# A change to a kernel

A Trainium2 kernel in raw Bass. Each change is traced through the code before it is run; then its result is given, and at the end why.

## The inputs

From the reference program:

~~~python
kernel_name = 'mk_xattn_ffn_d1_seqx_r2_876ec2'
~~~

The reference program's inputs, by name, type and shape:

~~~text
x: float32 [4, 1024, 512]
ctx_1024: float32 [4, 2048, 512]
mask_BxS_bf1: bool [4, 1024]
L0_xattn_W_q: float32 [512, 512]
L0_xattn_W_k: float32 [512, 512]
L0_xattn_W_v: float32 [512, 512]
L0_xattn_W_o: float32 [512, 512]
L0_ffn_rhs: float32 [512, 512]
~~~

## The kernel

This version passes the check below. Parts that the changes do not touch are left out, as marked.

~~~python
import math
from contextlib import ExitStack
import concourse.bass as bass
from concourse import mybir
F32, F32R, BF16, U8, I32 = mybir.dt.float32, mybir.dt.float32r, mybir.dt.bfloat16, mybir.dt.uint8, mybir.dt.int32
ALU, ACT, AX = mybir.AluOpType, mybir.ActivationFunctionType, mybir.AxisListType
B, SQ, SK, D, H = 4, 1024, 2048, 512, 16
DH = D // H
G = 4
P = 128
KC = D // P
QB = 512
KT = SK // P
STEPS = 2 * KT
LAG = 2
RING = 4
CTX_HALF = 256
ROWS = 256
EPS = 1e-5
ROUND = 1.5 * 2 ** 23
CLIP = 50.0
SAFE_NORMS = 0.96 * CLIP * CLIP * DH
CREDIT = 1
BOTH = {
    0: [("load_orows",), ("load_xr", 0), ("load_raw", 0), ("load_x", 0)],
    2: [("split", 0)],
    3: [("O", 0, 0)], 4: [("O", 0, 1)],
    5: [("quant", 0), ("K", 0, 0)], 6: [("load_raw", 1), ("K", 0, 1)], 7: [("K", 0, 2)], 8: [("K", 0, 3)],
    9: [("N", 0, "k"), ("V", 0, 0, 0)], 10: [("V", 0, 0, 1), ("T", 0)], 11: [("V", 0, 1, 0), ("stats", 0)],
    12: [("V", 0, 1, 1), ("F", 0), ("apply", 0)], 13: [("split", 1), ("load_xr", 1)],
    14: [("O", 1, 0)], 15: [("O", 1, 1)],
    16: [("X", 0), ("K", 1, 0), ("quant", 1)], 17: [("load_x", 1), ("K", 1, 1)], 18: [("K", 1, 2)],
    19: [("K", 1, 3), ("stats", 1)], 20: [("N", 1, "k"), ("T", 1), ("V", 1, 0, 0), ("apply", 1)], 21: [("V", 1, 0, 1), ("X", 1)],
    22: [("F", 1), ("Q", 0)], 23: [("Q", 1)], 24: [("Q", 2)], 25: [("Q", 3)],
    26: [("N", 2, "q"), ("V", 1, 1, 0)], 27: [("V", 1, 1, 1)], 28: [("bound",)], 30: [("flag",)],
}
ALONE = {
    0: [("load_raw", 0), ("load_x", 0), ("split", 0), ("stats", 0)], 1: [("apply", 0), ("X", 0)],
# ... lines 39 to 42 left out
    18: [("N", 1, "k"), ("V", 1, 0, 0)], 19: [("V", 1, 0, 1), ("bound",)], 20: [("V", 1, 1, 0)], 21: [("V", 1, 1, 1), ("flag",)],
}
PIECES = "KVXQOTFN"
STAGE_C = ("O", "T", "F", "load_orows", "load_xr", "quant")
class Segment:
    def __init__(self, a, b, c, prev, more, batches, parts, direct=()):
        self.a, self.b, self.c = a, b, c
        self.prev = prev
        self.more = more
        self.batches, self.parts = batches, parts
        self.n = (batches[1] - batches[0]) * (parts[1] - parts[0])
        self.plan = BOTH if b else ALONE
        self.direct = direct
        self.added = [kt for kt in range(KT) if kt not in direct]
        self.adds = len(self.added) - 1
    def at(self, slot):
        return [p for p in self.plan.get(slot, []) if (self.c if p[0] in STAGE_C else self.a)]
    def pieces(self, slot):
        return [p for p in self.at(slot) if p[0] in PIECES]
    def tiles(self):
        out = []
        for slot in range(STEPS):
            for p in self.pieces(slot):
                if p[0] not in "VO" or p[-1] == 0:
                    out.append(p[:-1] if p[0] in "VO" else p)
        return out
    def nth(self, *tile):
        return self.tiles().index(tile) + 1
    def adds_to(self, kt):
        return max(self.added.index(kt), 1) if kt in self.added else None
DIRECT4, DIRECT7 = (3, 7, 11, 15), (2, 4, 6, 9, 11, 13, 15)
SEGMENTS = [
    Segment(1, 0, 0, 0, 0, (-1, 0), (0, 4)),
    Segment(1, 1, 0, 0, 1, (0, 1), (0, 1), DIRECT4),
    Segment(1, 1, 0, 1, 1, (0, 1), (1, 4), DIRECT4),
    Segment(1, 1, 1, 1, 1, (1, 3), (0, 4), DIRECT4),
    Segment(0, 1, 1, 1, 1, (3, 4), (0, 3), DIRECT4),
    Segment(0, 1, 1, 1, 0, (3, 4), (3, 4), DIRECT4),
    Segment(0, 0, 0, 1, 0, (4, 5), (0, 1), DIRECT4),
]
COUNTS = {
    "x_loaded": (32, 0, 0), "raw_loaded": (32, 0, 0), "orows_loaded": (0, 0, 32), "xr_loaded": (0, 0, 32),
    "k_loaded0": (0, 64, 0), "k_loaded1": (0, 64, 0), "k_loaded2": (0, 64, 0), "k_loaded3": (0, 64, 0),
    "v_loaded0": (0, 16, 0), "v_loaded1": (0, 16, 0), "v_loaded2": (0, 16, 0), "v_loaded3": (0, 16, 0),
# ... lines 87 to 91 left out
    "scores_full": (0, 64, 0), "step_summed": (0, 32, 0), "acc_summed": (0, 2, 0),
    "tile_full": (21, 0, 6),
    "squared": (12, 0, 0),
    "exp_done": (0, 64, 0), "hi_done": (14, 0, 0), "v_copied": (4, 0, 0), "qT_copied": (0, 0, 2),
    "denoms_copied": (0, 2, 0), "sums_copied": (0, 2, 0),
    "norms_read": (3, 0, 0), "bound_ready": (1, 0, 0), "flag_ready": (1, 0, 0),
    "probs_ready": (0, 32, 0), "add_done": (0, 2 * (KT - 1 - len(DIRECT4)), 0), "lo_done": (14, 0, 0), "recips_ready": (0, 2, 0),
    "dve_chain": (7, 0, 14), "var_ready": (2, 0, 2), "xn_ready": (2, 0, 0),
    "x1_done": (0, 0, 2), "rounded": (0, 0, 2), "q8_ready": (0, 0, 2), "y_scaled": (0, 0, 2),
    "ctx_hi_done": (2, 0, 0), "ctx_split": (2, 0, 0), "rstd_ready": (2, 0, 2), "y_added": (0, 0, 2),
    "attn_normed": (0, 4, 0), "attn_split": (0, 2, 0),
}
class Counter:
    def __init__(self, sems, s, it):
        self.sems, self.it, self.s = sems, it, s
        self.seg = SEGMENTS[s] if s < len(SEGMENTS) else None
    def per(self, name, seg):
        a, b, c = COUNTS[name]
        return a * seg.a + b * seg.b + c * seg.c
    def wait_alone(self, eng, name, k):
        self.wait(eng, name, k)
        eng.sem_inc(self.sems["waits_alone"], 1)
    def wait(self, eng, name, k):
        base = CREDIT + sum(self.per(name, g) * g.n for g in SEGMENTS[:self.s]) + k
        if self.seg is None or self.seg.n == 1:
            if base >= 1:
                eng.wait_ge(self.sems[name], base)
            return
        per = self.per(name, self.seg)
        assert base >= 1, (name, k, self.s)
        eng.wait_ge(self.sems[name], self.it * per + base if per else base)
def program(nc, x, ctxT, mask, wqT, wkT, wvT, woT, rhsT, out):
    es = ExitStack()
    with es:
        def sb(name, shape, dt=F32):
            return es.enter_context(nc.sbuf_tensor(name, shape, dt))
        def pb(name, shape, dt=F32):
            return es.enter_context(nc.psum_tensor(name, shape, dt))
        def sem(name):
            return es.enter_context(nc.semaphore(name))
        k_parts = nc.dram_tensor("k_parts", (B * G, 2, P, SK), F32).ap()
        q_parts = nc.dram_tensor("q_parts", (B * G, 2, P, SQ), F32).ap()
        v_parts = nc.dram_tensor("v_parts", (B * G, P, KT, P), F32).ap()
        o_parts = nc.dram_tensor("o_parts", (B * G, 2, P, SQ), F32).ap()
        recip_row = nc.dram_tensor("recip_row", (G, QB), F32).ap()
# ... lines 137 to 142 left out
        ones = sb("ones", [P, DH])
# ... lines 144 to 146 left out
        minus_half = sb("minus_half", [P, 1])
# ... lines 148 to 151 left out
        acc = sb("acc", [P, G, QB])
        raw = sb("raw", [P, KC, CTX_HALF])
        ctx_hi = sb("ctx_hi", [P, KC, CTX_HALF], F32R)
        ctx_lo = sb("ctx_lo", [P, KC, CTX_HALF], F32R)
# ... lines 156 to 158 left out
        row_hi = sb("row_hi", [P, KC, ROWS], F32R)
        row_lo = sb("row_lo", [P, KC, ROWS], F32R)
        x_in = sb("x_in", [P, D])
        xr = sb("xr", [P, D])
        normed = sb("normed", [P, D])
        q8 = sb("q8", [P, D], BF16)
        qT = sb("qT", [P, KC, P], BF16)
        stats = sb("stats", [P, 6])
        mean_var = sb("mean_var", [P, 2])
        var_eps = sb("var_eps", [P, 1])
        rstd = sb("rstd", [P, 1])
        amax = sb("amax", [P, 1])
        row_scale = sb("row_scale", [P, 1])
        inv_scale = sb("inv_scale", [P, 1])
# ... lines 173 to 193 left out
        dsum = pb("dsum", [P, QB])
        tile = pb("tile", [P, 2, QB])
        names = list(COUNTS)
        sems = {n: sem(n) for n in names}
# ... lines 198 to 203 left out
        NCONST = 6
        def runs(eng, body):
            for s, seg in enumerate(SEGMENTS):
                if seg.n == 1:
                    body(seg, Counter(sems, s, 0), 0)
                else:
                    with eng.Fori(0, seg.n) as it:
                        body(seg, Counter(sems, s, it), it)
        TAIL = SQ // P
# ... lines 213 to 225 left out
        def last_rows_sync(sp):
            for n in ("step_summed", "add_done"):
                t_start.wait_alone(sp, n, 0)
            for half in range(2):
                sp.dma_start(t_x[:, half * 4:half * 4 + 4, :], x[first_tile + half * 4:first_tile + half * 4 + 4, :, :].rearrange("t p d -> p t d")) \
                    .then_inc(ts["x_loaded"], 16)
            t_start.wait_alone(sp, "o_stored", 0)
            t_start.wait_alone(sp, "tile_full", 0)
            for c in range(G):
                if c >= 2:
                    sp.wait_ge(ts["o_full"], 2 * (c - 1))
                for part in range(2):
                    sp.dma_start(t_rows[c % 2][part][:, :, :].bitcast(F32),
                                 o_parts[(B - 1) * G:B * G, part, :, c * ROWS:(c + 1) * ROWS].rearrange("g p t -> p g t")) \
                        .then_inc(ts[f"rows_loaded{c}"], 16)
            for t in range(TAIL):
                sp.wait_ge(ts["y_added"], t + 1)
                sp.dma_start(out[first_tile + t, :, :], t_n[:, t, :]).then_inc(ts["y_stored"], 16)
            sp.wait_ge(ts["y_stored"], 16 * TAIL)
            t_start.wait_alone(sp, "y_stored", 0)
# ... lines 246 to 248 left out
            def project(t):
                if t % 2 == 0:
                    pe.wait_ge(ts[f"rows_loaded{t // 2}"], 32)
                if t >= 4:
                    pe.wait_ge(ts["x1_done"], t - 3)
                hi, lo = t_rows[t // 2 % 2]
                rows = slice(t % 2 * P, (t % 2 + 1) * P)
                three_passes(scores[:, t % 4, :], (lambda kc: hi[:, kc, rows], lambda kc: lo[:, kc, rows]),
                             (lambda kc: w_hi["o"][:, kc, :], lambda kc: w_lo["o"][:, kc, :]), None).then_inc(ts["o_full"], 1)
            def transpose(t):
                pe.wait_ge(ts["q8_ready"], t + 1)
                if t >= 2:
                    pe.wait_ge(ts["qT_copied"], t - 1)
                for kc in range(KC):
                    last = nc.tensor.transpose(tile[:, t % 2, 0:QB // 2].bitcast(BF16)[:, kc * P:(kc + 1) * P],
                                               t_q8[:, t, kc * P:(kc + 1) * P], ident_bf[:, :])
                last.then_inc(ts["t_full"], 1)
            def feed_forward(t):
                pe.wait_ge(ts["qT_copied"], t + 1)
                if t >= 2:
                    pe.wait_ge(ts["y_scaled"], t - 1)
                for kc in range(KC):
                    last = nc.tensor.matmul((wsum, dsum)[t % 2][:, :], t_qT[:, t, kc, :], rhs_q[:, kc, :],
                                            start=(kc == 0), stop=(kc == KC - 1))
                last.then_inc(ts["f_full"], 1)
# ... lines 274 to 280 left out
            def apply(t):
                act.wait_ge(ts["shifted"], t + 1)
                nc.scalar.activation(t_n[:, t, :], t_x[:, t, :], ACT.Identity, bias=t_var[:, t:t + 1], scale=t_rstd[:, t:t + 1]) \
                    .then_inc(ts["applied"], 1)
            def whole(t):
                act.wait_ge(ts["rounded"], t + 1)
                nc.scalar.activation(t_q8[:, t, :], t_n[:, t, :], ACT.Copy, bias=-ROUND).then_inc(ts["q8_ready"], 1)
            def copy(t):
                act.wait_ge(ts["t_full"], t + 1)
                nc.scalar.copy(t_qT[:, t, :, :], tile[:, t % 2, 0:QB // 2].bitcast(BF16).rearrange("p (k t) -> p k t", k=KC)) \
                    .then_inc(ts["qT_copied"], 1)
# ... lines 292 to 297 left out
            def link(ins):
                nonlocal chain
                chain += 1
                ins.then_inc(ts["chain"], 1)
                dve.wait_ge(ts["chain"], chain)
            def residual(t):
                dve.wait_ge(ts["x_loaded"], 32)
                dve.wait_ge(ts["o_full"], t + 1)
                nc.vector.scalar_tensor_tensor(t_x[:, t, :], scores[:, t % 4, :], mask_f[:, first_tile + t:first_tile + t + 1],
                                               t_x[:, t, :], ALU.mult, ALU.add).then_inc(ts["x1_done"], 1)
                dve.wait_ge(ts["x1_done"], t + 1)
                link(nc.vector.bn_stats(t_stats[:, t, :], t_x[:, t, :]))
                link(nc.vector.bn_aggr(t_mean_var[:, t, :], t_stats[:, t, :]))
                nc.vector.tensor_scalar(t_var[:, t:t + 1], t_mean_var[:, t, 1:2], EPS, None, ALU.add).then_inc(ts["var_ready"], 1)
            def shift(t):
                dve.wait_ge(ts["rstd_ready"], t + 1)
                nc.vector.tensor_scalar(t_var[:, t:t + 1], t_rstd[:, t:t + 1], t_mean_var[:, t, 0:1], -1.0, ALU.mult, ALU.mult) \
                    .then_inc(ts["shifted"], 1)
            def quantise(t):
                dve.wait_ge(ts["applied"], t + 1)
                link(nc.vector.tensor_reduce(t_amax[:, t:t + 1], t_n[:, t, :], AX.X, ALU.max, apply_absolute_value=True))
                link(nc.vector.tensor_scalar(t_scale[:, t:t + 1], t_amax[:, t:t + 1], 1e-12, 1.0 / 127.0, ALU.max, ALU.mult))
                link(nc.vector.reciprocal(t_inv[:, t:t + 1], t_scale[:, t:t + 1]))
                nc.vector.tensor_scalar(t_n[:, t, :], t_n[:, t, :], t_inv[:, t:t + 1], ROUND, ALU.mult, ALU.add).then_inc(ts["rounded"], 1)
            def scale(t):
                dve.wait_ge(ts["f_full"], t + 1)
                nc.vector.scalar_tensor_tensor(t_n[:, t, :], (wsum, dsum)[t % 2][:, :], t_scale[:, t:t + 1], rhs_scale[:, :],
                                               ALU.mult, ALU.mult).then_inc(ts["y_scaled"], 1)
# ... lines 326 to 333 left out
        def last_rows_gpsimd(pool):
            def power(t):
                pool.wait_ge(ts["var_ready"], t + 1)
                nc.gpsimd.tensor_tensor(t_rstd[:, t:t + 1], t_var[:, t:t + 1], minus_half[:, :], ALU.pow).then_inc(ts["rstd_ready"], 1)
            def add(t):
                pool.wait_ge(ts["y_scaled"], t + 1)
                nc.gpsimd.tensor_tensor(t_n[:, t, :], t_n[:, t, :], t_x[:, t, :], ALU.add).then_inc(ts["y_added"], 1)
            for t in range(TAIL + 2):
                if t < TAIL:
                    power(t)
                if t >= 2:
                    add(t - 2)
        @block.sync
        def _(sp):
# ... lines 348 to 354 left out
            def load_k(c, j, quarter):
                src = k_parts[bass.ds(j, 1), :, :, quarter * 4 * P:(quarter + 1) * 4 * P]
                for part in range(2):
                    for twice in range(2):
                        at = 64 * twice + 32 * part
                        sp.dma_start(k_stack[at:at + DH, quarter, :, :].bitcast(F32),
                                     src[:, part].rearrange("o (h d) t -> d (o h) t", d=DH)).then_inc(sems[f"k_loaded{quarter}"], 16)
            def load_v(j, quarter):
                sp.dma_start(v_sb[:, 4 * quarter:4 * quarter + 4, :],
                             v_parts[bass.ds(j, 1), :, 4 * quarter:4 * quarter + 4, :].rearrange("o p t n -> p (o t) n")) \
                    .then_inc(sems[f"v_loaded{quarter}"], 16)
            def load_q(j, qb):
                src = q_parts[bass.ds(j, 1), :, :, qb * QB:(qb + 1) * QB]
                for r in range(4):
                    sp.dma_start(q_stack[DH * r:DH * r + DH, qb, :, :].bitcast(F32),
                                 src[:, r // 2].rearrange("o (h d) t -> d (o h) t", d=DH)).then_inc(sems[f"q_loaded{qb}"], 16)
            def iteration(seg, ct, b, c):
                j = b * G + c
                seen_hi = seen = stage = 0
                n_tile = {"V": 0}
                for slot in range(STEPS):
                    for p in seg.at(slot):
                        kind, t = p[0], p[-1]
                        if kind == "load_orows":
                            ct.wait_alone(sp, "tile_full", 0)
                            ct.wait_alone(sp, "o_stored", -32)
                            for part, dst in ((0, row_hi), (1, row_lo)):
                                sp.dma_start(dst[:, :, :].bitcast(F32),
                                             o_parts[bass.ds((b - 1) * G, G), part, :, bass.ds(c * ROWS, ROWS)].rearrange("g p t -> p g t")) \
                                    .then_inc(sems["orows_loaded"], 16)
                        elif kind == "load_xr":
                            ct.wait_alone(sp, "y_added", t)
                            sp.dma_start(xr[:, :], x[bass.ds((j - G) * 2 + t, 1), :, :].rearrange("o p d -> p (o d)")) \
                                .then_inc(sems["xr_loaded"], 16)
# ... lines 389 to 396 left out
                            ct.wait_alone(sp, "tile_full", seg.nth("X", 0) if t else 0)
# ... lines 398 to 438 left out
                                    .then_inc(sems["o_stored"], 16)
# ... lines 440 to 455 left out
                            n_tile["V"] += 1
                            ct.wait_alone(sp, "v_copied", n_tile["V"])
# ... lines 458 to 463 left out
            for s, seg in enumerate(SEGMENTS):
                if s == 1:
                    first = Counter(sems, s, 0)
                    for n in ("hi_stored0", "hi_stored1", "lo_stored0", "lo_stored1", "v_stored"):
                        first.wait_alone(sp, n, 0)
                    for quarter in range(3):
                        load_k(first, 0, quarter)
                        if quarter == 0:
                            load_q(0, 0)
                        load_v(0, quarter)
                (b0, b1), (c0, c1) = seg.batches, seg.parts
                if seg.n == 1:
                    iteration(seg, Counter(sems, s, 0), b0, c0)
                elif b1 - b0 == 1:
                    with sp.Fori(c0, c1) as c:
                        iteration(seg, Counter(sems, s, c - c0 if c0 else c), b0, c)
                else:
                    with sp.Fori(b0, b1) as b:
                        with sp.Fori(c0, c1) as c:
                            iteration(seg, Counter(sems, s, (b - b0) * G + c), b, c)
            last_rows_sync(sp)
        @block.tensor
        def _(pe):
# ... lines 487 to 502 left out
            def three_passes(dst, stat, mov, half):
                (sh, sl), (mh, ml) = stat, mov
                todo = [(kc, s, m) for kc in range(KC) for s, m in ((sh, mh), (sl, mh), (sh, ml))]
                lo, hi = {None: (0, len(todo)), 0: (0, len(todo) // 2), 1: (len(todo) // 2, len(todo))}[half]
                for n in range(lo, hi):
                    kc, s, m = todo[n]
                    last = nc.tensor.matmul(dst, s(kc), m(kc), start=(n == 0), stop=(n == len(todo) - 1))
                return last
            def body(seg, ct, it):
# ... lines 512 to 535 left out
                def scores_of(n):
                    qb, kt = divmod(n, KT)
                    if kt == 0:
                        ct.wait(pe, f"q_loaded{qb}", 64)
                    if qb == 0 and kt % 4 == 0:
                        ct.wait(pe, f"k_loaded{kt // 4}", 64)
                    for pair in range(2):
                        ct.wait(pe, "exp_done", 2 * n + pair - 1)
                        for h in (2 * pair, 2 * pair + 1):
                            last = nc.tensor.matmul(scores[:, h, :], k_stack[:, kt // 4, h, (kt % 4) * P:(kt % 4 + 1) * P],
                                                    q_stack[:, qb, h, :], start=True, stop=True)
                        last.then_inc(sems["scores_full"], 1)
                def sums_of(n):
# ... lines 549 to 551 left out
                    if qb == 0 and kt % 4 == 0:
                        ct.wait(pe, f"v_loaded{kt // 4}", 16)
                    ct.wait(pe, "probs_ready", n + 1)
                    for h in range(G):
                        last = nc.tensor.matmul(wsum[DH * h:DH * h + DH, :], v_sb[:, kt, DH * h:DH * h + DH],
                                                probs[:, n % RING, h, :], start=(kt == 0), stop=(kt == KT - 1))
                    if kt in seg.direct:
                        for h in range(G):
                            last = nc.tensor.matmul(dsum[DH * h:DH * h + DH, :], ones[:, :], probs[:, n % RING, h, :],
                                                    start=(kt == seg.direct[0]), stop=(kt == KT - 1))
                    last.then_inc(sems["step_summed"], 1)
                    if kt == seg.added[-1]:
                        ct.wait(pe, "add_done", seg.adds * (2 * (n // STEPS) + qb + 1))
                        for h in range(G):
                            last = nc.tensor.matmul(dsum[DH * h:DH * h + DH, :], ones[:, :], acc[:, h, :], start=False, stop=False)
                        last.then_inc(sems["acc_summed"], 1)
                for slot in range(STEPS):
                    if seg.b:
# ... lines 570 to 631 left out
                            last.then_inc(sems["tile_full"], 1)
# ... lines 633 to 637 left out
        def _(act):
# ... lines 639 to 644 left out
            def body(seg, ct, it):
                full = hi = v = t = stage = 0
                for slot in range(STEPS):
                    if seg.b:
                        kt = slot % KT
                        for pair in range(2):
                            ct.wait(act, "scores_full", 2 * slot + pair + 1)
                            if pair == 0 and (seg.prev or slot >= RING):
                                old = slot - RING
                                ct.wait(act, "step_summed", old + 1)
                                oq, ok = divmod(old % STEPS, KT)
                                if ok in seg.added:
                                    ct.wait(act, "add_done", seg.adds * (2 * (old // STEPS) + oq) + seg.adds_to(ok))
                            nc.scalar.activation(probs[:, slot % RING, 2 * pair:2 * pair + 2, :], scores[:, 2 * pair:2 * pair + 2, :],
                                                 ACT.Exp, scale=1.0 / math.sqrt(DH)).then_inc(sems["exp_done"], 1)
                    for p in seg.at(slot):
                        kind = p[0]
                        if kind == "split":
                            hf = p[1]
                            ct.wait(act, "raw_loaded", 16 * (hf + 1))
                            ct.wait(act, "tile_full", seg.nth("V", 0, 1) if hf else 0)
                            nc.scalar.copy(ctx_hi[:, :, :], raw[:, :, :]).then_inc(sems["ctx_hi_done"], 1)
                        if kind == "quant":
                            ct.wait(act, "rounded", p[1] + 1)
                            nc.scalar.activation(q8[:, :], normed[:, :], ACT.Copy, bias=-ROUND).then_inc(sems["q8_ready"], 1)
                        if kind not in PIECES or kind in "VO" and p[-1] == 0:
                            continue
                        full += 1
                        bank = (full - 1) % 2
                        if kind in "KXQVT":
                            ct.wait(act, "tile_full", full)
                        if kind in "KQ":
                            s, u = stage % 2, stage // 2
                            ct.wait(act, f"hi_stored{s}", 16 * u)
                            ct.wait(act, "lo_done", hi)
                            ct.wait(act, "v_stored", 16 * v)
                            nc.scalar.activation(squares[:, p[-1], :], tile[:, bank, 0:ROWS], ACT.Square).then_inc(sems["squared"], 1)
                            nc.scalar.copy(stage_hi[:, s, :], tile[:, bank, 0:ROWS]).then_inc(sems["hi_done"], 1)
                            stage += 1
                            hi += 1
                        elif kind == "X":
                            ct.wait(act, "tile_full", seg.nth("O", 1) if seg.c else 0)
                            nc.scalar.copy(row_hi[:, :, p[1] * P:(p[1] + 1) * P],
                                           tile[:, bank, :].rearrange("p (k t) -> p k t", k=KC)).then_inc(sems["hi_done"], 1)
                            hi += 1
                        elif kind == "V":
                            ct.wait(act, "v_stored", 16 * v)
                            nc.scalar.copy(v_stage[:, :], tile[:, bank, :]).then_inc(sems["v_copied"], 1)
                            v += 1
                        elif kind == "T":
                            nc.scalar.copy(qT[:, :, :], tile[:, bank, 0:QB // 2].bitcast(BF16).rearrange("p (k t) -> p k t", k=KC)) \
                                .then_inc(sems["qT_copied"], 1)
                    for first, k, on in ((0, 0, seg.prev), (KT, 1, seg.b)):
                        if on and slot == first + 1:
                            ct.wait(act, "step_summed", KT * k)
                            ct.wait(act, "attn_normed", 2 * (k - 1))
                            nc.scalar.copy(denoms[:, :], dsum[:, :]).then_inc(sems["denoms_copied"], 1)
                            ct.wait(act, "o_stored", 32 * (k - 1))
                            nc.scalar.copy(sums[:, :], wsum[:, :]).then_inc(sems["sums_copied"], 1)
            runs(act, body)
            last_rows_scalar(act)
        @block.vector
        def _(dve):
            chain = [0]
            def link(ins):
                chain[0] += 1
                ins.then_inc(rhs_chain, 1)
                dve.wait_ge(rhs_chain, chain[0])
# ... lines 713 to 739 left out
            def iteration(seg, ct, it, clip):
                links = adds = full = lo = stage = var = 0
                i_c = it + sum(g.n for g in SEGMENTS[:ct.s] if g.c)
                def link2(ins):
                    nonlocal links
                    links += 1
                    ins.then_inc(sems["dve_chain"], 1)
                    ct.wait(dve, "dve_chain", links)
                def layer_stats(src):
                    nonlocal var
                    link2(nc.vector.bn_stats(stats[:, :], src))
                    dve.sem_inc(sems["waits_alone"], 1)
                    link2(nc.vector.bn_aggr(mean_var[:, :], stats[:, :]))
                    ct.wait(dve, "rstd_ready", var)
                    nc.vector.tensor_scalar(var_eps[:, :], mean_var[:, 1:2], EPS, None, ALU.add).then_inc(sems["var_ready"], 1)
                    var += 1
                lo_exp, hi_exp = math.exp(-CLIP), math.exp(CLIP)
                def row_work(p):
                    nonlocal full, stage, lo
                    kind, t = p[0], p[1] if len(p) > 1 else 0
                    if kind == "split" and not seg.b:
                        ct.wait(dve, "ctx_hi_done", t + 1)
                        nc.vector.tensor_tensor(ctx_lo[:, :, :], raw[:, :, :], ctx_hi[:, :, :].bitcast(F32), ALU.subtract) \
                            .then_inc(sems["ctx_split"], 1)
                    elif kind == "stats":
                        ct.wait(dve, "x_loaded", 16 * (t + 1))
                        layer_stats(x_in[:, :])
                    elif kind == "apply":
                        ct.wait(dve, "rstd_ready", var)
                        nc.vector.tensor_scalar(x_in[:, :], x_in[:, :], mean_var[:, 0:1], rstd[:, 0:1], ALU.subtract, ALU.mult) \
                            .then_inc(sems["xn_ready"], 1)
                    elif kind == "bound":
                        nc.vector.tensor_scalar(safe[:, :], norms[:, 0:1], norms[:, 1:2], SAFE_NORMS, ALU.mult, ALU.is_le) \
# ... lines 773 to 776 left out
                    elif kind == "quant":
                        ct.wait(dve, "rstd_ready", var)
                        ct.wait(dve, "y_stored", 16 * t)
                        link2(nc.vector.tensor_scalar(normed[:, :], xr[:, :], mean_var[:, 0:1], rstd[:, 0:1], ALU.subtract, ALU.mult))
                        link2(nc.vector.tensor_reduce(amax[:, :], normed[:, :], AX.X, ALU.max, apply_absolute_value=True))
                        link2(nc.vector.tensor_scalar(row_scale[:, :], amax[:, :], 1e-12, 1.0 / 127.0, ALU.max, ALU.mult))
                        link2(nc.vector.reciprocal(inv_scale[:, :], row_scale[:, :]))
# ... lines 784 to 794 left out
                            .then_inc(sems["lo_done"], 1)
# ... lines 796 to 801 left out
                                                row_hi[:, :, cols].bitcast(F32), ALU.subtract).then_inc(sems["lo_done"], 1)
                        lo += 1
                    elif kind == "O":
                        link2(nc.vector.tensor_copy(mask_cur[:, :], mask_f[:, bass.ds(i_c * 2 + t, 1)]))
                        ct.wait(dve, "tile_full", full)
                        ct.wait(dve, "xr_loaded", 16 * (t + 1))
                        nc.vector.scalar_tensor_tensor(xr[:, :], tile[:, bank, :], mask_cur[:, 0:1], xr[:, :], ALU.mult, ALU.add) \
                            .then_inc(sems["x1_done"], 1)
                        ct.wait(dve, "x1_done", t + 1)
                        layer_stats(xr[:, :])
                    elif kind == "N":
                        ct.wait(dve, "tile_full", full)
                        nc.vector.tensor_reduce(norm[:, :], tile[0:H, bank, 0:ROWS], AX.X, ALU.max).then_inc(sems["norms_read"], 1)
                        ct.wait(dve, "norms_read", t + 1 if seg.b else (1, 3, 2)[t])
                        col = slice(0, 1) if p[2] == "k" else slice(1, 2)
                        link2(nc.vector.tensor_tensor(norms[:, col], norms[:, col], norm[:, :], ALU.max))
                    elif kind == "F":
                        ct.wait(dve, "tile_full", full)
                        nc.vector.scalar_tensor_tensor(normed[:, :], tile[:, bank, :], row_scale[:, 0:1], rhs_scale[:, :], ALU.mult, ALU.mult) \
                            .then_inc(sems["y_scaled"], 1)
# ... lines 822 to 829 left out
                                .then_inc(sems["probs_ready"], 1)
                        else:
                            dve.sem_inc(sems["probs_ready"], 1)
# ... lines 833 to 841 left out
                            nc.vector.tensor_tensor(acc[:, :, :], other, probs[:, slot % RING, :, :], ALU.add).then_inc(sems["add_done"], 1)
# ... lines 843 to 846 left out
                            nc.vector.reciprocal(recip_c[:, :], den_c[:, :]).then_inc(sems["recips_ready"], 1)
# ... lines 848 to 852 left out
            def body(seg, ct, it):
                if not seg.b:
                    iteration(seg, ct, it, False)
                    return
                ct.wait_alone(dve, "flag_ready", 0)
                is_safe = dve.value_load(all_safe[0:1, 0:1], min_val=0, max_val=1)
                with dve.If(is_safe == 0):
                    iteration(seg, ct, it, True)
                with dve.Else():
                    iteration(seg, ct, it, False)
# ... lines 863 to 865 left out
        def _(pool):
            nc.gpsimd.memset(ident[:, :], 0.0).then_inc(const_made, 1)
            nc.gpsimd.memset(ident_bf[:, :], 0.0).then_inc(const_made, 1)
            pool.wait_ge(const_made, 5)
            nc.gpsimd.affine_select(out=ident[:, :], in_=ident[:, :], compare_op=ALU.not_equal, fill=1.0,
                                    base=0, pattern=[[-1, P]], channel_multiplier=1)
            nc.gpsimd.affine_select(out=ident_bf[:, :], in_=ident_bf[:, :], compare_op=ALU.not_equal, fill=1.0,
                                    base=0, pattern=[[-1, P]], channel_multiplier=1).then_inc(const_made, 1)
            def body(seg, ct, it):
                var = 0
                def split_ctx(hf):
                    ct.wait(pool, "ctx_hi_done", hf + 1)
                    nc.gpsimd.tensor_tensor(ctx_lo[:, :, :], raw[:, :, :], ctx_hi[:, :, :].bitcast(F32), ALU.subtract) \
                        .then_inc(sems["ctx_split"], 1)
                def power():
                    nonlocal var
                    var += 1
                    ct.wait(pool, "var_ready", var)
                    nc.gpsimd.tensor_tensor(rstd[:, :], var_eps[:, :], minus_half[:, :], ALU.pow).then_inc(sems["rstd_ready"], 1)
                def normalise(k):
                    ct.wait(pool, "recips_loaded", 16 * k)
                    ct.wait(pool, "sums_copied", k)
                    nc.gpsimd.tensor_tensor(o_hi[:, :], sums[:, :], denoms[:, :], ALU.mult).then_inc(sems["attn_normed"], 1)
                    nc.gpsimd.tensor_tensor(sums[:, :], sums[:, :], denoms[:, :], ALU.mult).then_inc(sems["attn_normed"], 1)
                    ct.wait(pool, "attn_normed", 2 * k)
                    nc.gpsimd.tensor_tensor(sums[:, :], sums[:, :], o_hi[:, :].bitcast(F32), ALU.subtract).then_inc(sems["attn_split"], 1)
                for slot in range(STEPS):
                    for p in seg.at(slot):
                        if p[0] == "split" and seg.b:
                            split_ctx(p[1])
                        if p[0] == "stats" or p[0] == "O" and p[2] == 1:
                            power()
                        if p[0] == "F":
                            ct.wait(pool, "y_scaled", p[1] + 1)
                            nc.gpsimd.tensor_tensor(normed[:, :], normed[:, :], xr[:, :], ALU.add).then_inc(sems["y_added"], 1)
                    for first, k, on in ((0, 0, seg.prev), (KT, 1, seg.b)):
                        if on and slot == first + 8:
                            normalise(k)
            runs(pool, body)
            last_rows_gpsimd(pool)
def kernel(**inputs):
# ... lines 907 to 909 left out
    def chunks(w):
        return np.ascontiguousarray(w.reshape(KC, P, D).transpose(1, 0, 2))
# ... lines 912 to 921 left out
    args = {n: nc.dram_tensor(n, a.shape, mybir.dt.from_np(a.dtype), kind="ExternalInput").ap() for n, a in arrays.items()}
    y = nc.dram_tensor("y", (B * SQ // P, P, D), F32, kind="ExternalOutput").ap()
# ... lines 924 to 927 left out
~~~

## The check

Each version is built for the chip and then run in the instruction-level simulator with its race detector on. The run must end, and the outputs must be finite and agree with the reference within bounds. A version can fail by a data race, a semaphore race, a deadlock, NaN or inf, wrong values, a read of memory that it has not written, or a refusal by the build. The simulator fills memory that was never written with NaN and refuses most reads of bytes that still belong to an earlier tile.

## Change 1, to the kernel above

~~~diff
--- before.py
+++ after.py
@@ -22,17 +22,17 @@
 SAFE_NORMS = 0.96 * CLIP * CLIP * DH
 CREDIT = 1
 BOTH = {
-    0: [("load_orows",), ("load_xr", 0), ("load_raw", 0), ("load_x", 0)],
-    2: [("split", 0)],
-    3: [("O", 0, 0)], 4: [("O", 0, 1)],
-    5: [("quant", 0), ("K", 0, 0)], 6: [("load_raw", 1), ("K", 0, 1)], 7: [("K", 0, 2)], 8: [("K", 0, 3)],
-    9: [("N", 0, "k"), ("V", 0, 0, 0)], 10: [("V", 0, 0, 1), ("T", 0)], 11: [("V", 0, 1, 0), ("stats", 0)],
-    12: [("V", 0, 1, 1), ("F", 0), ("apply", 0)], 13: [("split", 1), ("load_xr", 1)],
-    14: [("O", 1, 0)], 15: [("O", 1, 1)],
-    16: [("X", 0), ("K", 1, 0), ("quant", 1)], 17: [("load_x", 1), ("K", 1, 1)], 18: [("K", 1, 2)],
-    19: [("K", 1, 3), ("stats", 1)], 20: [("N", 1, "k"), ("T", 1), ("V", 1, 0, 0), ("apply", 1)], 21: [("V", 1, 0, 1), ("X", 1)],
-    22: [("F", 1), ("Q", 0)], 23: [("Q", 1)], 24: [("Q", 2)], 25: [("Q", 3)],
-    26: [("N", 2, "q"), ("V", 1, 1, 0)], 27: [("V", 1, 1, 1)], 28: [("bound",)], 30: [("flag",)],
+    0: [("load_xr", 0), ("load_raw", 0), ("load_x", 0), ("O", 0, 0)], 1: [("O", 0, 1)],
+    2: [("split", 0)], 3: [("quant", 0)],
+    4: [("load_raw", 1), ("K", 0, 0)], 5: [("whole", 0), ("K", 0, 1)], 6: [("K", 0, 2)], 7: [("T", 0), ("K", 0, 3)],
+    8: [("N", 0, "k"), ("V", 0, 0, 0)], 9: [("V", 0, 0, 1), ("F", 0), ("stats", 0)], 10: [("V", 0, 1, 0), ("apply", 0)],
+    11: [("V", 0, 1, 1), ("X", 0)],
+    12: [("split", 1), ("load_xr", 1), ("load_x", 1)],
+    13: [("O", 1, 0)], 14: [("O", 1, 1), ("stats", 1)],
+    15: [("K", 1, 0), ("apply", 1)], 16: [("K", 1, 1), ("quant", 1)], 17: [("K", 1, 2), ("X", 1)], 18: [("K", 1, 3), ("whole", 1)],
+    19: [("N", 1, "k"), ("Q", 0)], 20: [("T", 1), ("Q", 1)], 21: [("Q", 2)], 22: [("F", 1), ("Q", 3)],
+    23: [("N", 2, "q"), ("V", 1, 0, 0)], 24: [("V", 1, 0, 1)], 25: [("V", 1, 1, 0)], 26: [("V", 1, 1, 1)],
+    27: [("bound",)], 28: [("next_orows",)], 29: [("flag",)],
 }
 ALONE = {
     0: [("load_raw", 0), ("load_x", 0), ("split", 0), ("stats", 0)], 1: [("apply", 0), ("X", 0)],
@@ -43,7 +43,8 @@
     18: [("N", 1, "k"), ("V", 1, 0, 0)], 19: [("V", 1, 0, 1), ("bound",)], 20: [("V", 1, 1, 0)], 21: [("V", 1, 1, 1), ("flag",)],
 }
 PIECES = "KVXQOTFN"
-STAGE_C = ("O", "T", "F", "load_orows", "load_xr", "quant")
+STAGE_C = ("O", "T", "F", "next_orows", "load_xr", "quant", "whole")
+DIRECT = (4, 8)
 class Segment:
     def __init__(self, a, b, c, prev, more, batches, parts, direct=()):
         self.a, self.b, self.c = a, b, c
@@ -52,6 +53,7 @@
         self.batches, self.parts = batches, parts
         self.n = (batches[1] - batches[0]) * (parts[1] - parts[0])
         self.plan = BOTH if b else ALONE
+        assert all(kt < KT - RING for kt in direct)
         self.direct = direct
         self.added = [kt for kt in range(KT) if kt not in direct]
         self.adds = len(self.added) - 1
@@ -70,15 +72,14 @@
         return self.tiles().index(tile) + 1
     def adds_to(self, kt):
         return max(self.added.index(kt), 1) if kt in self.added else None
-DIRECT4, DIRECT7 = (3, 7, 11, 15), (2, 4, 6, 9, 11, 13, 15)
 SEGMENTS = [
     Segment(1, 0, 0, 0, 0, (-1, 0), (0, 4)),
-    Segment(1, 1, 0, 0, 1, (0, 1), (0, 1), DIRECT4),
-    Segment(1, 1, 0, 1, 1, (0, 1), (1, 4), DIRECT4),
-    Segment(1, 1, 1, 1, 1, (1, 3), (0, 4), DIRECT4),
-    Segment(0, 1, 1, 1, 1, (3, 4), (0, 3), DIRECT4),
-    Segment(0, 1, 1, 1, 0, (3, 4), (3, 4), DIRECT4),
-    Segment(0, 0, 0, 1, 0, (4, 5), (0, 1), DIRECT4),
+    Segment(1, 1, 0, 0, 1, (0, 1), (0, 1)),
+    Segment(1, 1, 0, 1, 1, (0, 1), (1, 4)),
+    Segment(1, 1, 1, 1, 1, (1, 3), (0, 4)),
+    Segment(0, 1, 1, 1, 1, (3, 4), (0, 3), DIRECT),
+    Segment(0, 1, 1, 1, 0, (3, 4), (3, 4), DIRECT),
+    Segment(0, 0, 0, 1, 0, (4, 5), (0, 1)),
 ]
 COUNTS = {
     "x_loaded": (32, 0, 0), "raw_loaded": (32, 0, 0), "orows_loaded": (0, 0, 32), "xr_loaded": (0, 0, 32),
@@ -92,13 +93,13 @@
     "scores_full": (0, 64, 0), "step_summed": (0, 32, 0), "acc_summed": (0, 2, 0),
     "tile_full": (21, 0, 6),
     "squared": (12, 0, 0),
-    "exp_done": (0, 64, 0), "hi_done": (14, 0, 0), "v_copied": (4, 0, 0), "qT_copied": (0, 0, 2),
+    "exp_done": (0, 64, 0), "ctx_hi_done": (2, 0, 0), "hi_done": (14, 0, 0), "v_copied": (4, 0, 0), "qT_copied": (0, 0, 2),
     "denoms_copied": (0, 2, 0), "sums_copied": (0, 2, 0),
     "norms_read": (3, 0, 0), "bound_ready": (1, 0, 0), "flag_ready": (1, 0, 0),
-    "probs_ready": (0, 32, 0), "add_done": (0, 2 * (KT - 1 - len(DIRECT4)), 0), "lo_done": (14, 0, 0), "recips_ready": (0, 2, 0),
+    "probs_ready": (0, 32, 0), "add_done": (0, None, 0), "ctx_split": (2, 0, 0), "lo_done": (14, 0, 0), "recips_ready": (0, 2, 0),
     "dve_chain": (7, 0, 14), "var_ready": (2, 0, 2), "xn_ready": (2, 0, 0),
     "x1_done": (0, 0, 2), "rounded": (0, 0, 2), "q8_ready": (0, 0, 2), "y_scaled": (0, 0, 2),
-    "ctx_hi_done": (2, 0, 0), "ctx_split": (2, 0, 0), "rstd_ready": (2, 0, 2), "y_added": (0, 0, 2),
+    "rstd_ready": (2, 0, 2), "y_added": (0, 0, 2),
     "attn_normed": (0, 4, 0), "attn_split": (0, 2, 0),
 }
 class Counter:
@@ -107,6 +108,8 @@
         self.seg = SEGMENTS[s] if s < len(SEGMENTS) else None
     def per(self, name, seg):
         a, b, c = COUNTS[name]
+        if name == "add_done":
+            b = 2 * seg.adds
         return a * seg.a + b * seg.b + c * seg.c
     def wait_alone(self, eng, name, k):
         self.wait(eng, name, k)
@@ -368,6 +371,11 @@
                 for r in range(4):
                     sp.dma_start(q_stack[DH * r:DH * r + DH, qb, :, :].bitcast(F32),
                                  src[:, r // 2].rearrange("o (h d) t -> d (o h) t", d=DH)).then_inc(sems[f"q_loaded{qb}"], 16)
+            def load_orows(ct, b, c):
+                for part, dst in ((0, row_hi), (1, row_lo)):
+                    sp.dma_start(dst[:, :, :].bitcast(F32),
+                                 o_parts[bass.ds((b - 1) * G, G), part, :, bass.ds(c * ROWS, ROWS)].rearrange("g p t -> p g t")) \
+                        .then_inc(sems["orows_loaded"], 16)
             def iteration(seg, ct, b, c):
                 j = b * G + c
                 seen_hi = seen = stage = 0
@@ -375,13 +383,10 @@
                 for slot in range(STEPS):
                     for p in seg.at(slot):
                         kind, t = p[0], p[-1]
-                        if kind == "load_orows":
-                            ct.wait_alone(sp, "tile_full", 0)
-                            ct.wait_alone(sp, "o_stored", -32)
-                            for part, dst in ((0, row_hi), (1, row_lo)):
-                                sp.dma_start(dst[:, :, :].bitcast(F32),
-                                             o_parts[bass.ds((b - 1) * G, G), part, :, bass.ds(c * ROWS, ROWS)].rearrange("g p t -> p g t")) \
-                                    .then_inc(sems["orows_loaded"], 16)
+                        if kind == "next_orows" and seg.more:
+                            ct.wait_alone(sp, "tile_full", seg.nth("Q", 3) if seg.a else seg.nth("O", 1))
+                            ct.wait_alone(sp, "o_stored", 64)
+                            load_orows(ct, *((b + 1, 0) if isinstance(c, int) and c == G - 1 else (b, c + 1)))
                         elif kind == "load_xr":
                             ct.wait_alone(sp, "y_added", t)
                             sp.dma_start(xr[:, :], x[bass.ds((j - G) * 2 + t, 1), :, :].rearrange("o p d -> p (o d)")) \
@@ -471,6 +476,11 @@
                         if quarter == 0:
                             load_q(0, 0)
                         load_v(0, quarter)
+                if seg.c and not SEGMENTS[s - 1].c:
+                    first = Counter(sems, s, 0)
+                    first.wait_alone(sp, "tile_full", 0)
+                    first.wait_alone(sp, "o_stored", -32)
+                    load_orows(first, seg.batches[0], 0)
                 (b0, b1), (c0, c1) = seg.batches, seg.parts
                 if seg.n == 1:
                     iteration(seg, Counter(sems, s, 0), b0, c0)
@@ -479,7 +489,7 @@
                         iteration(seg, Counter(sems, s, c - c0 if c0 else c), b0, c)
                 else:
                     with sp.Fori(b0, b1) as b:
-                        with sp.Fori(c0, c1) as c:
+                        for c in range(G):
                             iteration(seg, Counter(sems, s, (b - b0) * G + c), b, c)
             last_rows_sync(sp)
         @block.tensor
@@ -558,12 +568,13 @@
                     if kt in seg.direct:
                         for h in range(G):
                             last = nc.tensor.matmul(dsum[DH * h:DH * h + DH, :], ones[:, :], probs[:, n % RING, h, :],
-                                                    start=(kt == seg.direct[0]), stop=(kt == KT - 1))
+                                                    start=(kt == seg.direct[0]), stop=False)
                     last.then_inc(sems["step_summed"], 1)
-                    if kt == seg.added[-1]:
+                    if kt == KT - 1:
                         ct.wait(pe, "add_done", seg.adds * (2 * (n // STEPS) + qb + 1))
                         for h in range(G):
-                            last = nc.tensor.matmul(dsum[DH * h:DH * h + DH, :], ones[:, :], acc[:, h, :], start=False, stop=False)
+                            last = nc.tensor.matmul(dsum[DH * h:DH * h + DH, :], ones[:, :], acc[:, h, :],
+                                                    start=not seg.direct, stop=True)
                         last.then_inc(sems["acc_summed"], 1)
                 for slot in range(STEPS):
                     if seg.b:
@@ -664,7 +675,7 @@
                             ct.wait(act, "raw_loaded", 16 * (hf + 1))
                             ct.wait(act, "tile_full", seg.nth("V", 0, 1) if hf else 0)
                             nc.scalar.copy(ctx_hi[:, :, :], raw[:, :, :]).then_inc(sems["ctx_hi_done"], 1)
-                        if kind == "quant":
+                        if kind == "whole":
                             ct.wait(act, "rounded", p[1] + 1)
                             nc.scalar.activation(q8[:, :], normed[:, :], ACT.Copy, bias=-ROUND).then_inc(sems["q8_ready"], 1)
                         if kind not in PIECES or kind in "VO" and p[-1] == 0:
@@ -683,7 +694,7 @@
                             stage += 1
                             hi += 1
                         elif kind == "X":
-                            ct.wait(act, "tile_full", seg.nth("O", 1) if seg.c else 0)
+                            ct.wait(act, "tile_full", seg.nth("O", p[1]) if seg.c else 0)
                             nc.scalar.copy(row_hi[:, :, p[1] * P:(p[1] + 1) * P],
                                            tile[:, bank, :].rearrange("p (k t) -> p k t", k=KC)).then_inc(sems["hi_done"], 1)
                             hi += 1
@@ -696,7 +707,7 @@
                                 .then_inc(sems["qT_copied"], 1)
                     for first, k, on in ((0, 0, seg.prev), (KT, 1, seg.b)):
                         if on and slot == first + 1:
-                            ct.wait(act, "step_summed", KT * k)
+                            ct.wait(act, "acc_summed", k)
                             ct.wait(act, "attn_normed", 2 * (k - 1))
                             nc.scalar.copy(denoms[:, :], dsum[:, :]).then_inc(sems["denoms_copied"], 1)
                             ct.wait(act, "o_stored", 32 * (k - 1))
@@ -757,7 +768,7 @@
                 def row_work(p):
                     nonlocal full, stage, lo
                     kind, t = p[0], p[1] if len(p) > 1 else 0
-                    if kind == "split" and not seg.b:
+                    if kind == "split":
                         ct.wait(dve, "ctx_hi_done", t + 1)
                         nc.vector.tensor_tensor(ctx_lo[:, :, :], raw[:, :, :], ctx_hi[:, :, :].bitcast(F32), ALU.subtract) \
                             .then_inc(sems["ctx_split"], 1)
@@ -873,10 +884,6 @@
                                     base=0, pattern=[[-1, P]], channel_multiplier=1).then_inc(const_made, 1)
             def body(seg, ct, it):
                 var = 0
-                def split_ctx(hf):
-                    ct.wait(pool, "ctx_hi_done", hf + 1)
-                    nc.gpsimd.tensor_tensor(ctx_lo[:, :, :], raw[:, :, :], ctx_hi[:, :, :].bitcast(F32), ALU.subtract) \
-                        .then_inc(sems["ctx_split"], 1)
                 def power():
                     nonlocal var
                     var += 1
@@ -891,8 +898,6 @@
                     nc.gpsimd.tensor_tensor(sums[:, :], sums[:, :], o_hi[:, :].bitcast(F32), ALU.subtract).then_inc(sems["attn_split"], 1)
                 for slot in range(STEPS):
                     for p in seg.at(slot):
-                        if p[0] == "split" and seg.b:
-                            split_ctx(p[1])
                         if p[0] == "stats" or p[0] == "O" and p[2] == 1:
                             power()
                         if p[0] == "F":
~~~

### Trace

1. The hunks in order.
- `BOTH` is re-timed. "O" 0 moves to slots 0-1, "quant" 0 to 3, a new "whole" follows each "quant", "stats" 1 moves from 19 to 14, "quant" 1 stays at 16, and "next_orows" sits at 28. Touches tile banks, row_hi/row_lo, x_in, xr, normed, mean_var, rstd.
- `STAGE_C` and `DIRECT = (4, 8)`; an assert keeps direct steps below 12.
- `SEGMENTS`: segments 1-3 and 6 get no direct steps, 4 and 5 get (4, 8).
- `COUNTS`/`per`: add_done becomes `2 * seg.adds`.
- SP: `load_orows` helper, prefetch for the next part, first load before segment 3, and the inner loop over c is unrolled.
- PE: direct dsum matmuls use stop=False; the acc matmul moves to kt 15 with `start=not seg.direct`.
- ACT: "whole" makes q8; X waits for its own O; the denoms copy waits acc_summed.
- DVE takes over the ctx_lo subtraction; Pool loses it.

2. Names and counts. `"add_done": (0, None, 0)` would fail if multiplied, but `per` sets b first. Direct () gives adds = 15, hence 30 per part; (4, 8) gives 13, hence 26. Segment 0 has b = 0 and counts 0. For the ACT probs reuse at slot 0, old = -4 and ok = 12: with () the target is 15*(-2+1)+12 = -3, and with (4, 8) it is 13*(-1)+10 = -3. The waits agree across a segment border, because both direct steps lie below 12.

3. Prefetch of o rows. Could "next_orows" overwrite row_hi/row_lo under a reader? It waits `seg.nth("Q", 3)` when a = 1; Q 3 follows both X and both O in the plan, and the later V tiles use ctx. With a = 0 it waits O 1, the last row reader there. Does the source exist? At c = 3 it reads columns 0..255 of batch b, which are in the first q half of each part; `o_stored` 64 covers the previous part's second half and this part's first (32 each, as the `32 * (k - 1)` wait implies). Later columns are loaded an iteration or more afterwards. The first load, before segment 3, waits -32, leaving only a second half outstanding, while it needs columns 0..255. Segment 4 ends by loading c = 3 for segment 5, whose `more` is 0. These close. Where SP issues the store before slot 28 is left out (part of iteration), so that order is not judged.

4. The ctx_lo move. DVE waits `ctx_hi_done` t+1. For hf = 1, ACT waited `seg.nth("V", 0, 1)` before rewriting ctx_hi, so by then PE has finished the reads of the old ctx_lo. ctx_split still rises twice per part. Closed.

5. The normalisation of xr. `layer_stats` writes one mean_var and var_eps for both users, and Pool's `power` writes one rstd. Which statistics does each consumer see in segment 3 (a = b = c = 1)?
- Half 0: O 0 ends at slot 1 and writes stats of xr (var = 1); "quant" 0 at slot 3 reads `mean_var[:, 0:1], rstd[:, 0:1]`; "stats" 0 at slot 9 overwrites them; "apply" 0 at 10 reads the x_in stats. Correct.
- Half 1: O 1 at slot 14 calls `layer_stats(xr[:, :])` (var = 3). In the same slot, later in the list, "stats" 1 calls `layer_stats(x_in[:, :])`, which rewrites mean_var, waits `rstd_ready` 3, rewrites var_eps and makes var = 4. Pool runs `power` twice, so rstd now belongs to x_in. "apply" 1 at slot 15 reads these. "quant" 1 at slot 16 waits `rstd_ready` 4 and computes `tensor_scalar(normed, xr, mean_var[:, 0:1], rstd[:, 0:1], ...)`.

So the second half of xr is normalised with the mean and rstd of x_in. The old plan had O 1 at 15, "quant" 1 at 16 and "stats" 1 at 19, so nothing came between. The printed "quant" branch takes no other operand, and no private copy of mean_var is made in the printed lines. Every access is ordered by dve_chain, var_ready and rstd_ready, so this gives neither a race nor a hang. It yields finite, wrong rows: x_in holds rows of the next batch, with their own mean and deviation per row. All eight trips of segment 3 are hit, 128 rows each. With a = 0 (segments 4 and 5) "stats" is skipped and the half is right.

6. The dsum start flag at segment borders. `sums_of` runs LAG = 2 behind, so n = -1 (kt 15 of the previous part's second half) falls in the next segment's body and uses that segment's `seg.direct`. Three lines of sums_of are left out, and the printed ones use plain `seg`.
- Segment 3 to 4: the old part has all 16 steps in acc and nothing in dsum. In segment 4 `not seg.direct` is False, so its acc matmul runs with start=False. The Trainium skill's PSUM page says a matmul without first_mm adds where has_written is set; the first half's sum left those bits set, and ACT's copy does not clear them. The denominator becomes the first half's sum plus the second's, about twice the true value, for batch 2, part 3, second half.
- Segment 5 to 6: dsum already holds steps 4 and 8. Segment 6 has direct = (), so start=True overwrites them, and 2 of 16 steps vanish from the last denominators.
- Middle trips of segment 4 carry the same direct set on both sides and are right.

On a chip these are finite and silent: the PSUM page says such a mistake gives wrong numbers and no error.

7. The remaining ACT and PE changes. The denoms copy waits `acc_summed` k, raised by the dsum matmul at kt 15, which follows wsum's kt 15 matmuls in PE order, and matmuls complete in program order per the TensorE page. The acc matmul waits add_done adds*(2*(n//STEPS)+qb+1): n = 15 gives adds, n = -1 gives 0. The waits before DVE's next write of acc are in the left-out part of iteration, so they are not seen. "whole" waits `rounded` t+1; slot 18 for t = 1 comes after T 0's copy in ACT order. X 0 waits O 0, the only O that reads columns 0..127. No cycle shows: load_xr 1 at slot 12 needs y_added 1 from F 0 at slot 9.

8. Weighing. Steps 5 and 6 give two independent faults that occur on every schedule, both ordered. Step 5 reaches 1024 output rows through the layer norm before quantisation. Step 6 mis-scales attention at two segment borders. Nothing printed shows a race, a hang, an unwritten read or an illegal operand ahead of them. The forecast is a completed run whose values differ from the reference, with the remaining doubt in the left-out waits and in the width of the bounds.

Verdict before the run: it gives wrong values (chance of passing: 4 in 100).

### Result

The version deadlocked.

~~~text
DeadlockException: Deadlock detected!
simulate(): machine quiescent with 18 timeline(s) still parked — deadlock:
  Core 0: SP waits for an instruction of its own.
  The program has branches, so an instruction said to be still to come may never run.
  Core 0: SP is stuck at I-1629 (EventSemaphore, just before kernel.py:376): o_stored (Sem119) is 289 and must be >= 321. SP I-1348 (DMACopy, kernel.py:443) adds 16 on each pass of its loop, and SP is stuck in that loop at I-1629; 25 more instructions would add to it.
  Core 0: ACT is stuck at I-8985 (RegisterAlu, just before kernel.py:669): scores_full (Sem125) is 323 and must be >= 324. PE I-5473 (Matmult, ke
~~~

## Trying a fix

SP waits in the `next_orows` branch: `o_stored` is 289 and must reach 321. The printed waits imply 32 per half, booked as 64 per part. Segment 1 has no previous part, so part p ends with 2p-1 halves. In segment 3's first trip the wait is 1 + 4*64 + 64 = 321, ten halves, but nine give 289; the tenth belongs to the next trip, behind SP. The `64` sets it off, and step 3 passed it. 32 covers both halves that step 3 needs. ACT's `scores_full` line (323, 324) is likely its backlog; the message is cut there. Steps 5 and 6 hold behind it: "stats" 1 and "apply" 1 must not come between O 1's statistics and "quant" 1, so here they go ahead of O 1's statistics, and sums of a previous part need that part's direct set, so segment 4's first part stands alone.

~~~diff
--- before.py
+++ after.py
@@ -29,6 +29,6 @@
     11: [("V", 0, 1, 1), ("X", 0)],
     12: [("split", 1), ("load_xr", 1), ("load_x", 1)],
-    13: [("O", 1, 0)], 14: [("O", 1, 1), ("stats", 1)],
-    15: [("K", 1, 0), ("apply", 1)], 16: [("K", 1, 1), ("quant", 1)], 17: [("K", 1, 2), ("X", 1)], 18: [("K", 1, 3), ("whole", 1)],
+    13: [("O", 1, 0), ("stats", 1)], 14: [("apply", 1), ("O", 1, 1)],
+    15: [("K", 1, 0)], 16: [("K", 1, 1), ("quant", 1)], 17: [("K", 1, 2), ("X", 1)], 18: [("K", 1, 3), ("whole", 1)],
     19: [("N", 1, "k"), ("Q", 0)], 20: [("T", 1), ("Q", 1)], 21: [("Q", 2)], 22: [("F", 1), ("Q", 3)],
     23: [("N", 2, "q"), ("V", 1, 0, 0)], 24: [("V", 1, 0, 1)], 25: [("V", 1, 1, 0)], 26: [("V", 1, 1, 1)],
@@ -78,8 +78,12 @@
     Segment(1, 1, 0, 1, 1, (0, 1), (1, 4)),
     Segment(1, 1, 1, 1, 1, (1, 3), (0, 4)),
-    Segment(0, 1, 1, 1, 1, (3, 4), (0, 3), DIRECT),
+    Segment(0, 1, 1, 1, 1, (3, 4), (0, 1), DIRECT),
+    Segment(0, 1, 1, 1, 1, (3, 4), (1, 3), DIRECT),
     Segment(0, 1, 1, 1, 0, (3, 4), (3, 4), DIRECT),
     Segment(0, 0, 0, 1, 0, (4, 5), (0, 1)),
 ]
+for before, seg in zip(SEGMENTS, SEGMENTS[1:]):
+    seg.carried = before.direct
+    assert seg.n == 1 or seg.carried == seg.direct
 COUNTS = {
     "x_loaded": (32, 0, 0), "raw_loaded": (32, 0, 0), "orows_loaded": (0, 0, 32), "xr_loaded": (0, 0, 32),
@@ -386,5 +390,5 @@
                         if kind == "next_orows" and seg.more:
                             ct.wait_alone(sp, "tile_full", seg.nth("Q", 3) if seg.a else seg.nth("O", 1))
-                            ct.wait_alone(sp, "o_stored", 64)
+                            ct.wait_alone(sp, "o_stored", 32)
                             load_orows(ct, *((b + 1, 0) if isinstance(c, int) and c == G - 1 else (b, c + 1)))
                         elif kind == "load_xr":
@@ -566,8 +570,9 @@
                         last = nc.tensor.matmul(wsum[DH * h:DH * h + DH, :], v_sb[:, kt, DH * h:DH * h + DH],
                                                 probs[:, n % RING, h, :], start=(kt == 0), stop=(kt == KT - 1))
-                    if kt in seg.direct:
+                    direct = seg.direct if n >= 0 else seg.carried
+                    if kt in direct:
                         for h in range(G):
                             last = nc.tensor.matmul(dsum[DH * h:DH * h + DH, :], ones[:, :], probs[:, n % RING, h, :],
-                                                    start=(kt == seg.direct[0]), stop=False)
+                                                    start=(kt == direct[0]), stop=False)
                     last.then_inc(sems["step_summed"], 1)
                     if kt == KT - 1:
@@ -575,5 +580,5 @@
                         for h in range(G):
                             last = nc.tensor.matmul(dsum[DH * h:DH * h + DH, :], ones[:, :], acc[:, h, :],
-                                                    start=not seg.direct, stop=True)
+                                                    start=not direct, stop=True)
                         last.then_inc(sems["acc_summed"], 1)
                 for slot in range(STEPS):
~~~

The wait becomes 289, the value that the message shows already reached, so SP goes on. Each consumer then reads its own row statistics, and both borders of the direct set get the right start flag. New risks are the extra segment in left-out code, the DVE waiting for `x_loaded` one slot earlier, and left-out waits on `acc` that the deadlock hid. Counts per part are unchanged, so a pass is more likely than not. Chance of passing: 71 in 100.

The patched version passed the check.

The run confirms that with `32` the deadlock is gone and the whole kernel agrees within bounds; it was not run on a chip. Changing that wait to `32` is a cure and adds no order: the prefetch stays at slot 28. The re-timed "stats" 1 and "apply" 1, the new segment and `carried` were not tested alone, so neither their need nor their effect is proven. They put the second x_in statistics ahead of O 1 on DVE and add one more copy of the part's code.

## Why change 1 failed

A wait that only a later instruction of the same queue can satisfy never ends. ACT copies a part's second half only at slot 1 of the next part, by `for first, k, on in ((0, 0, seg.prev), (KT, 1, seg.b))`, and SP issues the store.

Before the change, "load_orows" at slot 0 waited for `o_stored` -32, which left out exactly that late half.

A chip would hang on the same wait: the Trainium skill's page "Debugging Trainium Hangs" lists unsatisfiable semaphore waits as a cause.

The trace in hindsight. Step 3 closed the fatal line: "`o_stored` 64 covers the previous part's second half and this part's first". It took 64 as two stores from the part's start.

The printed ACT line `ct.wait(act, "o_stored", 32 * (k - 1))` shows the scale. With k = 1 it waits for 0 before overwriting `sums`, which still holds the previous part's second half. So 0 already covers that half, and 32 adds this part's first. Step 3 left the order of SP's stores unjudged, though ACT's slots decide it.

Step 7's "No cycle shows" and step 8's "Nothing printed shows a race, a hang" fall with it, and so do step 8's forecast of a completed run and the verdict of wrong values.

Steps 5 and 6 stand on the code, but no run showed their result: the deadlock came first, and the patched version mends both together with the wait.

To carry over. When a software-pipelined kernel gains a wait partway through an iteration, turn its offset into named events and check that none of them depends, directly or through another engine, on a later instruction of the waiting queue, its next iteration included.
